# A change to a kernel

A Trainium2 kernel in raw Bass. Each change is traced through the code before it is run; then its result is given, and at the end why.

## The inputs

From the reference program:

~~~python
kernel_name = 'mk_adaln_d1_jaxref_r8_71baa8'
_drawn_inputs = setup_inputs
def setup_inputs(seed: int=0):
    np.random.seed(seed)
    _w = jnp.asarray
    def _L0_attn_setup():
        import jax, jax.numpy as jnp
        import numpy as np
        HIDDEN = 256
        KEY = 256
        EPS = 1e-05
        key = jax.random.key(seed)
        k1, k2, k3 = jax.random.split(key, 3)
        B, S = (4, 256)
        x = jax.random.normal(k1, (B, S, HIDDEN), dtype=jnp.float32)
        bq = 1.0 / np.sqrt(HIDDEN)
        qkv = jax.random.uniform(k2, (HIDDEN, KEY * 3), minval=-bq, maxval=bq, dtype=jnp.float32)
        bo = 1.0 / np.sqrt(KEY)
        o_proj = jax.random.uniform(k3, (KEY, HIDDEN), minval=-bo, maxval=bo, dtype=jnp.float32)
        gamma = jnp.ones((HIDDEN,), dtype=jnp.float32)
        beta = jnp.zeros((HIDDEN,), dtype=jnp.float32)
        return {'x': x, 'qkv': qkv, 'o_proj': o_proj, 'gamma': gamma, 'beta': beta}
    _L0_attn_in = _L0_attn_setup()
    def _L0_ffn_setup():
        import jax, jax.numpy as jnp
        import numpy as np
        TOP_K = 4
        key = jax.random.key(seed)
        ks = jax.random.split(key, 8)
        B, S, D, E, H, HS = (2, 256, 256, 16, 128, 512)
        scaled = lambda k, shape, fan: jax.random.normal(k, shape, jnp.float32) * fan ** (-0.5)
        return {'x': jax.random.normal(ks[0], (B, S, D), jnp.float32), 'w_router': scaled(ks[1], (D, E), D), 'we1': scaled(ks[2], (E, D, H), D), 'we3': scaled(ks[3], (E, D, H), D), 'we2': scaled(ks[4], (E, H, D), H), 'ws1': scaled(ks[5], (D, HS), D), 'ws3': scaled(ks[6], (D, HS), D), 'ws2': scaled(ks[7], (HS, D), HS)}
    _L0_ffn_in = _L0_ffn_setup()
    _L0_c = _w((lambda *s: np.random.randn(*s).astype(np.float32) * 0.05)(2, 256))
    _L0_wmod = _w((lambda *s: np.random.randn(*s).astype(np.float32) * 0.05)(256, 6 * 256) * 256 ** (-0.5))
    _d = {'L0_attn_x': _L0_attn_in['x'], 'L0_attn_qkv': _L0_attn_in['qkv'], 'L0_attn_o_proj': _L0_attn_in['o_proj'], 'L0_attn_gamma': _L0_attn_in['gamma'], 'L0_attn_beta': _L0_attn_in['beta'], 'L0_ffn_w_router': _L0_ffn_in['w_router'], 'L0_ffn_we1': _L0_ffn_in['we1'], 'L0_ffn_we3': _L0_ffn_in['we3'], 'L0_ffn_we2': _L0_ffn_in['we2'], 'L0_ffn_ws1': _L0_ffn_in['ws1'], 'L0_ffn_ws3': _L0_ffn_in['ws3'], 'L0_ffn_ws2': _L0_ffn_in['ws2'], 'L0_c': _L0_c, 'L0_wmod': _L0_wmod}
    _x0 = _d['L0_attn_x']
    _d['L0_attn_x'] = jax.random.normal(jax.random.fold_in(jax.random.key(seed), 1), (2, 1024, 256), dtype=_x0.dtype)
    del _x0
    return _d
def setup_inputs(seed=0):
    import zlib
    import numpy as np
    out = dict(_drawn_inputs(seed))
    spreads = {'L0_attn_gamma': (1.0, 0.6), 'L0_attn_beta': (0.0, 0.8)}
    factors = {'L0_attn_qkv': 5.127,
     'L0_attn_o_proj': 5.288,
     'L0_ffn_w_router': 3.585,
     'L0_ffn_we1': 3.366,
     'L0_ffn_we3': 3.273,
     'L0_ffn_we2': 3.227,
     'L0_ffn_ws1': 7.321,
     'L0_ffn_ws3': 6.899,
     'L0_ffn_ws2': 6.845}
    for name, (base, spread) in spreads.items():
        noise = np.random.default_rng([zlib.crc32(name.encode()), seed]).standard_normal(out[name].shape)
        drawn = base * np.exp(spread * noise) if base else spread * noise
        out[name] = jnp.asarray(drawn.astype(out[name].dtype))
    for name, factor in factors.items():
        out[name] = (out[name] * factor).astype(out[name].dtype)
    return out
~~~

## The kernel

This version passes the check below. Parts that the changes do not touch are left out, as marked.

~~~python
from contextlib import ExitStack
import concourse.bass as bass
from concourse import mybir
F32 = mybir.dt.float32
F32R = mybir.dt.float32r
ALU = mybir.AluOpType
ACT = mybir.ActivationFunctionType
AX = mybir.AxisListType
P = 128
D = 256
DC = D // P
B, S = 2, 1024
T = B * S
NT = S // P
TILES = B * NT
E = 16
TOPK = 4
H = 128
HS = 512
SH = HS // H
EX = SH + E
TB = 512
NB = T // TB
BT = TB // P
EPS = 1e-5
BANK = 512
MASKED = -1e30
GATE_FLOOR = 0.25
W1, W3, W2, WX = 0, D, 2 * D, 3 * D
UN = 4
NG = EX // UN
PEELED = 3
FIRST = -5
LAST = TILES
KEY_SLOTS = NT + 2
SPLIT_MM = 3
EARLY, MID = 11, 16
def slot_of(t):
    return t if t < KEY_SLOTS else t - KEY_SLOTS
def key_runs(first, end):
    runs = []
    for t in range(first, end):
        if runs and slot_of(t) == runs[-1][1] + runs[-1][2]:
            runs[-1][2] += 1
        else:
            runs.append([t - first, slot_of(t), 1])
    return runs
def units_of(t):
    row, i = divmod(t, NT)
    first = row * UNITS + (i if i < BT else BT + 2 * (i - BT))
    return [(first + n // BT, n, min(BT, i + 1 - n)) for n in range(0, i + 1, BT)]
UNITS = BT + 2 * (NT - BT)
PT_RING = 3
ROUTE = NT + 3
def tile_of_unit(u):
    row, v = divmod(u, UNITS)
    return row * NT + (v if v < BT else BT + (v - BT) // 2)
R_SHIFTED = NT + 1
R_ROW = R_SHIFTED + 15
def adaln_block(nc, x, qkv, o_proj, gamma, beta, w_router, we1, we3, we2, ws1, ws3, ws2, c_in, wmod, out):
    cw_dram = nc.dram_tensor("cw_rows", (EX, T), F32, kind="Internal").ap()
    ctx = ExitStack()
    with ctx:
        def sb(name, shape, dt=F32):
            return ctx.enter_context(nc.sbuf_tensor(name, shape, dt))
        def sem(name):
            return ctx.enter_context(nc.semaphore(name))
        w_raw = sb("w_raw", [P, EX, WX])
        h2T_hi = sb("h2T_hi", [P, DC, T], F32R)
        h2T_lo = sb("h2T_lo", [P, DC, T], F32R)
# ... lines 71 to 73 left out
        gate_b = sb("gate_b", [P, NB, D])
# ... lines 75 to 94 left out
        def r_part(at, n):
            return rpool[:, at:at + n]
        KS = KEY_SLOTS * P
        V_HI, Q_HI, V_LO, Q_LO = 0, KEY_SLOTS * D, KEY_SLOTS * D + 2 * D, 2 * KEY_SLOTS * D + 2 * D
# ... lines 99 to 110 left out
        def vq(v0, q0, t):
            at = v0 + slot_of(t) * D
            apart = q0 + t % 2 * D - at
            return r_part(at, 2 * apart).rearrange("p (two x) -> p two x", two=2)[:, :, 0:D]
# ... lines 115 to 117 left out
        G_HI, G_LO = V_HI + (NT - 2) * D, V_LO + (NT - 2) * D
# ... lines 119 to 121 left out
        def f_part(at, n):
            return fpool[:, at:at + n]
# ... lines 124 to 145 left out
        h2f = stage[:, 2048:2560].rearrange("p (s c t) -> p s c t", s=2, c=DC)
# ... lines 147 to 155 left out
        ps = ctx.enter_context(nc.psum_tensor("ps", [P, 8, BANK], F32))
        X0, Y0, Y1, TR = 4, 6, 7, 6
        def score_banks(t):
            return ps[:, 2 * (t % 2):2 * (t % 2) + 2, :].rearrange("p b n -> p (b n)")[:, 0:(t % NT + 1) * P]
        def pv_out(t):
            if t == TILES - 1:
                return ps[:, Y1, 0:D]
            if NT <= t < NT + 2:
                return ps[:, 2 * (t % 2), BANK - D:BANK]
            return ps[:, 2 * (t % 2) + 1, 0:D]
# ... lines 166 to 176 left out
        s_const, s_ones, s_siluc, s_silub, s_gt, s_wt_mm, s_wt_a, s_wt_d = (sem(n) for n in (
            "const", "ones", "siluc", "silub", "gate_chain", "wT_mm", "wT_act", "wT_dve"))
        s_mod1_mm, s_ga_mm, s_cols_mm, s_gb_mm = (sem(n) for n in ("mod1_mm", "gate_a_mm", "mod_cols_mm", "gate_b_mm"))
        s_mod1, s_ga_raw, s_ga, s_cols, s_gb_raw = (sem(n) for n in (
            "mod1", "gate_a_raw", "gate_a", "mod_cols", "gate_b_raw"))
        s_gb = sem("gate_b")
        s_wr0 = sem("router_pad_zeroed")
        s_table, s_eps = sem("act_table"), sem("eps")
# ... lines 185 to 188 left out
        tl = {n: sem("t_" + n) for n in (
            "bn1", "stat1", "u", "h", "bn2", "stat2", "xlo", "negmax", "vqlo", "ptlo", "rinv", "x1", "bn3", "stat3",
            "hlo",
            "eps1", "rstd1", "eps2", "rstd2", "shift2", "rmul", "resid", "eps3", "rstd3", "shift3", "z2",
            "xT", "vq", "scores", "pT", "h2T", "pv",
            "xn", "xf", "xhi", "exp", "vqhi", "pthi", "h2f", "hhi")}
        def done(eng, stage_, t):
            if t >= 0:
                eng.wait_ge(tl[stage_], t + 1)
# ... lines 198 to 206 left out
        def load_weights(eng, first, end, sem_):
            for c in range(DC):
                rows = slice(c * P, (c + 1) * P)
                for w, at in ((we1, W1), (we3, W3)):
                    eng.dma_start(w_raw[:, first:end, at + c * P:at + (c + 1) * P],
                                  w[first - SH:end - SH, rows, :].rearrange("e p h -> p e h")).then_inc(sem_, 16)
            eng.dma_start(w_raw[:, first:end, W2:WX],
                          we2[first - SH:end - SH].rearrange("e p d -> p e d")).then_inc(sem_, 16)
        block = ctx.enter_context(nc.Block())
        @block.sync
        def _(sp):
            with nc.allow_non_contiguous_dma(reason="small column loads"):
                sp.dma_start(cols[:, 2:2 + B, :], c_in.rearrange("b (c p) -> p b c", p=P)).then_inc(s_ld_c, 16)
            def token_tile(t):
                done(sp, "resid", t - 4)
                sp.dma_start(x_in[:, t % 4, :], x_t[t // NT, t % NT]).then_inc(s_x[t % 4], 16)
# ... lines 223 to 248 left out
            sp.wait_ge(s_cols_mm, 1)
            sp.wait_ge(s_gb_mm, 2)
            load_weights(sp, MID, EX, s_ld_w2)
            for t in range(10, TILES):
                token_tile(t)
            def weights(b, e, k, n):
                if not (isinstance(n, int) and n < 2):
                    sp.wait_ge(s_g, n - 2 + 1)
                row = cw_dram[e:e + 1, :] if isinstance(e, int) else cw_dram[bass.ds(e, 1), :]
                cut = row[:, b * TB:(b + 1) * TB] if isinstance(b, int) else row[:, bass.ds(b * TB, TB)]
                sp.dma_start(cwb[:, k % 2, :], cut.broadcast_to((P, TB))).then_inc(s_cwb[k % 2], 16)
            def store(b):
                sp.wait_ge(s_final, b + 1)
                dst = out_t[b] if isinstance(b, int) else out_t[bass.ds(b, 1)].rearrange("a p t d -> (a p) t d")
                sp.dma_start(dst, y_out).then_inc(s_out, 16)
            def group(b, g):
                for k in range(UN):
                    e = g * UN + k
                    weights(b, e, k, b * EX + e)
# ... lines 268 to 276 left out
            done(sp, "pT", B * UNITS - 1)
            done(sp, "hlo", TILES - 1)
            load_weights(sp, EARLY, MID, s_ld_w3)
            sp.wait_ge(s_cwst, 16)
# ... lines 281 to 302 left out
            sp.wait_ge(s_out, 16 * (NB + 1))
        @block.gpsimd
        def _(pool):
            nc.gpsimd.memset(eps[:], EPS).then_inc(s_eps, 1)
            nc.gpsimd.memset(ident[:], 1.0).then_inc(s_const, 1)
            nc.gpsimd.memset(mask_raw, 0.0).then_inc(s_const, 1)
            nc.gpsimd.memset(minus_half[:], -0.5).then_inc(s_const, 1)
            nc.gpsimd.memset(shared_row[:], 1.0 / (TOPK + 1)).then_inc(s_const, 1)
            nc.gpsimd.memset(wr_raw, 0.0).then_inc(s_wr0, 1)
            pool.wait_ge(s_const, 4)
            pool.wait_ge(s_eps, 1)
            nc.gpsimd.affine_select(out=ident[:], in_=ident[:], compare_op=ALU.is_equal, fill=0.0, base=0,
                                    pattern=[[-1, P]], channel_multiplier=1).then_inc(s_const, 1)
            nc.gpsimd.affine_select(out=mask_raw, in_=mask_raw, compare_op=ALU.is_ge, fill=MASKED,
                                    base=0, pattern=[[-1, P]], channel_multiplier=1).then_inc(s_const, 1)
            def inverse_std(n, t, read_by):
                v, r = veps[:, n - 1, t % 4:t % 4 + 1], rstd[:, n - 1, t % 4:t % 4 + 1]
                done(pool, f"stat{n}", t)
                nc.gpsimd.tensor_tensor(v, mv[:, n - 1, t % 4, 1:2], eps[:], ALU.add).then_inc(tl[f"eps{n}"], 1)
                done(pool, f"eps{n}", t)
                done(pool, read_by, t - 4)
                nc.gpsimd.tensor_tensor(r, v, minus_half[:], ALU.pow).then_inc(tl[f"rstd{n}"], 1)
            def mean_shift(n, t):
                done(pool, f"rstd{n}", t)
                nc.gpsimd.tensor_scalar(shift[:, n - 1, t % 4:t % 4 + 1], mv[:, n - 1, t % 4, 0:1],
                                        rstd[:, n - 1, t % 4:t % 4 + 1], -1.0, ALU.mult, ALU.mult
                                        ).then_inc(tl[f"shift{n}"], 1)
            def norm_of_h(t):
                inverse_std(2, t, "xn")
                mean_shift(2, t)
            def residual(t):
                done(pool, "h", t)
                if t % NT == 0:
                    pool.wait_ge(s_ga, t // NT + 1)
                nc.gpsimd.tensor_tensor(x1[:, t, :], h[:, t % 2, :], mod[:, t // NT, 2 * D:3 * D], ALU.mult
                                        ).then_inc(tl["rmul"], 1)
                done(pool, "rmul", t)
                nc.gpsimd.tensor_tensor(x1[:, t, :], x1[:, t, :], x_in[:, t % 4, :], ALU.add
                                        ).then_inc(tl["resid"], 1)
            def norm2(t):
                inverse_std(3, t, "z2")
                mean_shift(3, t)
                done(pool, "shift3", t)
                done(pool, "h2T", t - 2)
                nc.gpsimd.tensor_scalar(z2[:, t % 2, :], x1[:, t, :], rstd[:, 2, t % 4:t % 4 + 1],
                                        shift[:, 2, t % 4:t % 4 + 1], ALU.mult, ALU.add).then_inc(tl["z2"], 1)
            def split_lo(e, k, n):
                pool.wait_ge(s_whi, n + 1)
                src = w_raw[:, e, :] if isinstance(e, int) else w_raw[:, bass.ds(e, 1), :].rearrange("p a w -> p (a w)")
                pool.nop(nofuse=True)
                nc.gpsimd.tensor_tensor(w_lo[k], src, w_hi[k].bitcast(F32), ALU.subtract
                                        ).then_inc(s_wlo, 1)
            for s in range(FIRST, LAST + 1):
                if 0 <= s - 2:
                    norm2(s - 2)
                if s == LAST - 1:
                    split_lo(0, 0, 0)
                    split_lo(1, 1, 1)
                if s == LAST:
                    split_lo(2, 2, 2)
                    split_lo(3, 3, 3)
                if 0 <= s + 3 < TILES:
                    residual(s + 3)
                if s + 5 < TILES:
                    inverse_std(1, s + 5, "h")
                if 0 <= s + 4 < TILES:
                    norm_of_h(s + 4)
            def finish(b):
                pool.wait_ge(s_gated, b + 1)
                x1_b = (x1[:, b * BT:(b + 1) * BT, :] if isinstance(b, int)
                        else x1[:, bass.ds(b * BT, BT), :])
                pool.nop(nofuse=True)
                nc.gpsimd.tensor_tensor(y_out, y_out, x1_b, ALU.add).then_inc(s_final, 1)
            def group(b, g, static=False, last=False):
                for k in range(UN):
                    e = g * UN + k + 2
                    if static and e >= EX:
                        if not last:
                            split_lo(e - EX, (k + 2) % UN, b * EX + e)
                    else:
                        split_lo(e, (k + 2) % UN, b * EX + e)
            def rest(b, first=1, last=False):
                with pool.Fori(first, NG - 1) as g:
                    group(b, g)
                group(b, NG - 1, static=True, last=last)
            norm2(TILES - 1)
            for n in range(UN, UN + 2):
                split_lo(n, n % UN, n)
            group(0, 1, static=True)
            rest(0, first=2)
            group(1, 0, static=True)
            finish(0)
            with pool.Fori(1, NB - 1) as b:
                rest(b)
                group(b + 1, 0, static=True)
                finish(b)
            rest(NB - 1, last=True)
            pool.wait_ge(s_gated, NB)
            nc.gpsimd.tensor_tensor(y_out[:, 0:BT // 2, :], y_out[:, 0:BT // 2, :],
                                    x1[:, TILES - BT:TILES - BT // 2, :], ALU.add).then_inc(s_final_half[0], 1)
        @block.scalar
        def _(act):
            def load_modulation(n):
                act.dma_start(wmod_sb[:, :, 2 * n * D:2 * (n + 1) * D],
                              wmod[:, 2 * n * D:2 * (n + 1) * D].rearrange("(c p) n -> p c n", p=P)
                              ).then_inc(s_ld_wmod[n], 16)
            tables = [0]
            def load_table(func):
                act.wait_ge(s_eps, 1)
                if tables[0]:
                    act.wait_ge(s_table, tables[0])
                nc.scalar.activation(table_out[:], eps[:], func).then_inc(s_table, 1)
                tables[0] += 1
# ... lines 416 to 432 left out
            nc.scalar.activation(wqk_hi, ps[:, 6, :].rearrange("p (c d) -> p c d", c=DC), ACT.Copy,
                                 scale=D ** -0.5).then_inc(s_wqk_hi, 1)
            def wvo_copy():
                act.wait_ge(s_wvo_mm, 1)
                nc.scalar.activation(wT_sb[:, 2, :, :], ps[:, 7, :].rearrange("p (c d) -> p c d", c=DC), ACT.Copy
                                     ).then_inc(s_wvo_raw, 1)
            def wvo_split(b):
                act.wait_ge(s_wvf, b + 1)
                nc.scalar.activation(wvo_hi[:, b, :, :], wT_sb[:, b, :, :], ACT.Copy).then_inc(s_wvo_hi, 1)
            def gate_a_copy():
                act.wait_ge(s_ga_mm, 2)
                nc.scalar.activation(mod[:, 1, 2 * D:3 * D], ps[:, 3, 0:D], ACT.Copy).then_inc(s_ga_raw, 1)
            def gate_b_copy():
                act.wait_ge(s_gb_mm, 2)
                nc.scalar.activation(gate_b[:, 0:NB:2, :], ps[:, 3, :].rearrange("p (b d) -> p b d", b=B), ACT.Copy
                                     ).then_inc(s_gb_raw, 1)
            def router_weights():
                act.wait_ge(s_ld_wr, 16)
                nc.scalar.activation(wr_hi[:], wr_raw, ACT.Copy).then_inc(s_wr_hi, 1)
            def split_hi(e, k, n):
                if not (isinstance(n, int) and n < UN):
                    act.wait_ge(s_y, n - UN + 1)
                src = w_raw[:, e, :] if isinstance(e, int) else w_raw[:, bass.ds(e, 1), :].rearrange("p a w -> p (a w)")
                nc.scalar.activation(w_hi[k], src, ACT.Copy).then_inc(s_whi, 1)
            def silu_step(k, n):
                act.wait_ge(s_ab, n + 1)
                if not (isinstance(n, int) and n < 2):
                    act.wait_ge(s_glo, n - 2 + 1)
                else:
                    done(act, "resid", TILES - 1)
                nc.scalar.activation(act_g[:, k % 2, :], ps[:, 2 * (k % 2), :], ACT.Silu).then_inc(s_silu, 1)
            def vq_hi(t):
                done(act, "vq", t)
                done(act, "scores", t - 2)
                if t >= KEY_SLOTS:
                    done(act, "pv", NT - 1)
                nc.scalar.activation(vq(V_HI, Q_HI, t), ps[:, Y1, :].rearrange("p (two x) -> p two x", two=2),
                                     ACT.Copy).then_inc(tl["vqhi"], 1)
            setup_part = {-2: [wvo_copy], -1: [lambda: vq_hi(0)], 0: [gate_a_copy], 2: [gate_b_copy],
                          3: [lambda: wvo_split(1), router_weights]}
            def router_exp(row):
                act.wait_ge(s_rt, row * R_ROW + R_SHIFTED)
                nc.scalar.activation(cw, cw, ACT.Exp).then_inc(s_rexp, 1)
            def cw_evac(row):
                act.wait_ge(s_cwT_mm, row + 1)
                nc.scalar.activation(cwT, ps[0:E, TR:TR + 2, :].rearrange("p b n -> p (b n)"), ACT.Copy
                                     ).then_inc(s_cwT, 1)
            def norm2_hi(t):
                done(act, "h2T", t)
                done(act, "hlo", t - 2)
                if t == 0:
                    act.wait_ge(s_cols, 1)
                for c in range(DC):
                    last = nc.scalar.activation(h2f[:, t % 2, c, :], ps[:, Y0, c * P:(c + 1) * P], ACT.Identity,
                                                scale=mod_cols[:, t // NT, 1, c:c + 1],
                                                bias=mod_cols[:, t // NT, 0, c:c + 1])
                last.then_inc(tl["h2f"], 1)
                done(act, "h2f", t)
                nc.scalar.activation(h2T_hi[:, :, t * P:(t + 1) * P], h2f[:, t % 2, :, :], ACT.Copy
                                     ).then_inc(tl["hhi"], 1)
            for s in range(FIRST, LAST + 1):
                for part in setup_part.get(s, ()):
                    part()
                if s == LAST:
                    silu_step(0, 0)
                t = s - 1
# ... lines 499 to 532 left out
                if 0 < s + 1 < TILES:
                    vq_hi(s + 1)
                if s == -2:
                    wvo_split(0)
# ... lines 537 to 551 left out
                if s == ROUTE + 2:
                    router_exp(0)
                if s == LAST - 2:
                    act.wait_ge(s_ld_w, 10 * 16)
                    done(act, "vqlo", TILES - 1)
                    split_hi(0, 0, 0)
                    split_hi(1, 1, 1)
                if s == LAST - 1:
                    split_hi(2, 2, 2)
                    split_hi(3, 3, 3)
                    load_table(ACT.Silu)
            def g_hi_step(k, n):
                act.wait_ge(s_g, n + 1)
                if not (isinstance(n, int) and n < 2):
                    act.wait_ge(s_y, n - 2 + 1)
                nc.scalar.activation(g_hi[:, k % 2, :], act_g[:, k % 2, :], ACT.Copy).then_inc(s_ghi, 1)
            def evac(b):
                act.wait_ge(s_y, b * EX + EX)
                if not (isinstance(b, int) and b == 0):
                    act.wait_ge(s_yT_mm, b)
                nc.scalar.activation(yT[:, 0, :], ps[:, 4, :], ACT.Copy).then_inc(s_ya, 1)
            def group(b, g, static=False, evac_of=None, last=False):
                for k in range(UN):
                    n = b * EX + (g * UN + k)
                    silu_step(k, n)
                    e = g * UN + k + 2
                    if static and e >= EX:
                        if not last:
                            split_hi(e - EX, (k + 2) % UN, n + 2)
                    else:
                        split_hi(e, (k + 2) % UN, n + 2)
                    if k == 1 and evac_of is not None:
                        evac(evac_of)
                    g_hi_step(k, n)
            def rest(b, first=1, last=False):
                with act.Fori(first, NG - 1) as g:
                    group(b, g)
                group(b, NG - 1, static=True, last=last)
            def logits_row1():
                act.wait_ge(s_lgT_mm, 4)
                act.wait_ge(s_cwst, 16)
                nc.scalar.activation(logitsT, ps[0:E, TR:TR + 2, :].rearrange("p b n -> p (b n)"), ACT.Copy
                                     ).then_inc(s_lgT, 1)
            between = {(0, 2): lambda: norm2_hi(TILES - 1), (0, 3): logits_row1, (1, 2): lambda: router_exp(1),
                       (2, 1): lambda: cw_evac(1)}
            for g in range(PEELED):
                for k in range(UN):
# ... lines 599 to 618 left out
        def _(dve):
# ... lines 620 to 626 left out
            def k_weights():
                dve.wait_ge(s_wt_mm, 2)
                nc.vector.tensor_copy(wT_sb[:, 1, :, :], ps[:, 7, :].rearrange("p (k c) -> p k c", k=DC)
                                      ).then_inc(s_wt_d, 1)
            def modulation1(b):
                dve.wait_ge(s_mod1_mm, b + 1)
                nc.vector.tensor_copy(mod[:, b, 0:D], ps[:, b, 0:D]).then_inc(s_mod1, 1)
                nc.vector.tensor_scalar(mod[:, b, D:2 * D], ps[:, b, D:2 * D], 1.0, None, ALU.add
                                        ).then_inc(s_mod1, 1)
            gates = [0]
            def gate(dst, src, tmp):
                def then(ins):
                    gates[0] += 1
                    ins.then_inc(s_gt, 1)
# ... lines 641 to 648 left out
                return nc.vector.scalar_tensor_tensor(out=dst, in0=tmp, scalar=-1.0, in1=dst, op0=ALU.add, op1=ALU.mult)
            def gate_a(b):
                dst = mod[:, b, 2 * D:3 * D]
                if b == 0:
                    dve.wait_ge(s_ga_mm, 1)
                    gate(dst, ps[:, 2, 0:D], gate_tmp).then_inc(s_ga, 1)
                else:
                    dve.wait_ge(s_ga_raw, 1)
                    dve.wait_ge(s_ga, 1)
                    gate(dst, dst, gate_tmp).then_inc(s_ga, 1)
            def wqk_split():
                dve.wait_ge(s_wqk_hi, 1)
                nc.vector.scalar_tensor_tensor(out=wqk_lo, in0=ps[:, 6, :].rearrange("p (c d) -> p c d", c=DC),
                                               scalar=D ** -0.5, in1=wqk_hi.bitcast(F32), op0=ALU.mult,
                                               op1=ALU.subtract).then_inc(s_wqk_lo, 1)
            def wvo_gate(b):
                dve.wait_ge(s_wvo_raw, 1)
                dve.wait_ge(s_ga, b + 1)
                for c in range(DC):
                    last = nc.vector.tensor_tensor(wT_sb[:, b, c, :], wT_sb[:, 2, c, :], mod[:, b, 2 * D:3 * D],
                                                   ALU.mult)
                last.then_inc(s_wvf, 1)
            def wvo_split(b):
                dve.wait_ge(s_wvo_hi, b + 1)
                nc.vector.tensor_tensor(wvo_lo[:, b, :, :], wT_sb[:, b, :, :], wvo_hi[:, b, :, :].bitcast(F32),
                                        ALU.subtract).then_inc(s_wvo_lo, 1)
            def modulation2():
                dve.wait_ge(s_cols_mm, 1)
                for half in range(2):
                    for c in range(DC):
                        src = ps[:, 4, (half * DC + c) * B:(half * DC + c + 1) * B]
                        last = nc.vector.tensor_scalar(mod_cols[:, :, half, c], src, float(half), None, ALU.add)
                last.then_inc(s_cols, 1)
            def gate_b_chain():
                dve.wait_ge(s_gb_raw, 1)
                one, two = gate_b[:, 0:NB:2, :], gate_b[:, 1:NB:2, :]
                gate(one, one, two).then_inc(s_gb, 1)
                dve.wait_ge(s_gb, 1)
                nc.vector.tensor_copy(two, one).then_inc(s_gb, 1)
            def router_weights():
                dve.wait_ge(s_wr_hi, 1)
                nc.vector.tensor_tensor(wr_lo[:], wr_raw, wr_hi[:].bitcast(F32), ALU.subtract).then_inc(s_wr_lo, 1)
            setup_part = {-4: [lambda: modulation1(0), k_weights], -3: [wqk_split, lambda: gate_a(0), lambda: wvo_gate(0)],
                          0: [modulation2], 4: [lambda: wvo_split(1)], 5: [router_weights]}
            setup_late = {0: [lambda: modulation1(1)], 1: [lambda: gate_a(1)], 2: [lambda: wvo_gate(1)]}
            def stats(n, src, t):
                done(dve, f"stat{n}", t - 4)
                nc.vector.bn_stats(bn[:, n - 1, t % 4, :], src).then_inc(tl[f"bn{n}"], 1)
            def stats_end(n, t, *read_by):
                done(dve, f"bn{n}", t)
                for stage_ in read_by:
                    done(dve, stage_, t - 4)
                nc.vector.bn_aggr(mv[:, n - 1, t % 4, :], bn[:, n - 1, t % 4, :]).then_inc(tl[f"stat{n}"], 1)
            def x_lo(t):
                at = slot_of(t) * P
                done(dve, "xhi", t)
                nc.vector.tensor_tensor(xnT_lo[:, :, at:at + P], xf[:, t % 2, :, :],
                                        xnT_hi[:, :, at:at + P].bitcast(F32), ALU.subtract).then_inc(tl["xlo"], 1)
            def vq_lo(t):
                done(dve, "vqhi", t)
                nc.vector.tensor_tensor(vq(V_LO, Q_LO, t), ps[:, Y1, :].rearrange("p (two x) -> p two x", two=2),
                                        vq(V_HI, Q_HI, t).bitcast(F32), ALU.subtract).then_inc(tl["vqlo"], 1)
            def norm2_lo(t):
                done(dve, "hhi", t)
                nc.vector.tensor_tensor(h2T_lo[:, :, t * P:(t + 1) * P], h2f[:, t % 2, :, :],
                                        h2T_hi[:, :, t * P:(t + 1) * P].bitcast(F32), ALU.subtract
                                        ).then_inc(tl["hlo"], 1)
            chain = [0]
            def link(ins):
                chain[0] += 1
                ins.then_inc(s_rt, 1)
            def settle():
                dve.wait_ge(s_rt, chain[0])
            full = (P, NT, E)
            def route_top(row):
                lg = logits[:, row * NT:(row + 1) * NT, :]
                dve.wait_ge(s_lg_mm, row + 1)
                nc.vector.tensor_copy(lg, ps[:, Y0, 0:NT * E].rearrange("p (t e) -> p t e", e=E)).then_inc(s_lg, 1)
                dve.wait_ge(s_lg, row + 1)
                for t in range(NT):
                    link(nc.vector.max(top8[:, t, :], lg[:, t, :]))
                settle()
                dve.wait_ge(s_cwT_mm, row)
                link(nc.vector.tensor_tensor(cw, lg, top8[:, :, 0:1].broadcast_to(full), ALU.subtract))
                assert chain[0] == row * R_ROW + R_SHIFTED
            def route_select(row):
# ... lines 735 to 766 left out
            def step(k, n, slot_round, between=None):
# ... lines 768 to 776 left out
                dve.wait_ge(s_ghi, n + 1)
                if not (isinstance(n, int) and n < 2):
                    dve.wait_ge(s_y, n - 2 + 1)
                nc.vector.tensor_tensor(g_lo[:, k % 2, :], act_g[:, k % 2, :], g_hi[:, k % 2, :].bitcast(F32),
                                        ALU.subtract).then_inc(s_glo, 1)
            for s in range(FIRST, LAST + 1):
                for part in setup_part.get(s, ()):
                    part()
                t = s - 1
                if 0 <= t < TILES:
                    for u, first, n in units_of(t):
                        done(dve, "pthi", u)
                        nc.vector.tensor_tensor(pT_lo[:, u % PT_RING, 0:n * P], ps[:, X0 + u % 2, 0:n * P],
                                                pT_hi[:, u % PT_RING, 0:n * P].bitcast(F32), ALU.subtract
                                                ).then_inc(tl["ptlo"], 1)
                a, c = s + 5, s + 4
# ... lines 793 to 798 left out
                if 0 <= c < TILES:
# ... lines 800 to 804 left out
                    nc.vector.scalar_tensor_tensor(out=h[:, c % 2, :], in0=x_in[:, c % 4, :],
                                                   scalar=mv[:, 0, c % 4, 0:1], in1=mod[:, c // NT, D:2 * D],
                                                   op0=ALU.subtract, op1=ALU.mult).then_inc(tl["u"], 1)
                t = s
                if 0 <= t < TILES:
# ... lines 810 to 813 left out
                if a < TILES:
                    stats_end(1, a, "u", "eps1")
                if 0 <= s + 2 < TILES and s > -1:
                    x_lo(s + 2)
                if 0 <= c < TILES:
# ... lines 819 to 825 left out
                    wvo_split(0)
                t = s - 1
                if 0 <= t < TILES:
                    done(dve, "exp", t)
                    done(dve, "x1", t - 4)
                    nc.vector.reciprocal(rinv[:, t % 4:t % 4 + 1], rowsum[:, t % 4:t % 4 + 1]
                                         ).then_inc(tl["rinv"], 1)
                if 0 <= s + 1 < TILES and s != -1:
                    vq_lo(s + 1)
                if 0 <= c < TILES:
                    done(dve, "h", c)
                    stats(2, h[:, c % 2, :], c)
                if s == LAST:
                    step(0, 0, 1, lambda: norm2_lo(TILES - 2))
                t = s - 1
                if 0 <= t < TILES:
                    done(dve, "rinv", t)
                    done(dve, "resid", t)
                    done(dve, "pv", t)
                    nc.vector.scalar_tensor_tensor(out=x1[:, t, :], in0=pv_out(t),
                                                   scalar=rinv[:, t % 4:t % 4 + 1], in1=x1[:, t, :],
                                                   op0=ALU.mult, op1=ALU.add).then_inc(tl["x1"], 1)
                if 0 <= c < TILES:
                    stats_end(2, c, "shift2")
                if 0 <= t < TILES:
                    done(dve, "x1", t)
                    stats(3, x1[:, t, :], t)
                if 0 <= s - 2 < TILES and s < LAST:
                    norm2_lo(s - 2)
                if 0 <= t < TILES:
                    stats_end(3, t, "shift3")
                for part in setup_late.get(s, ()):
                    part()
                if s == ROUTE + 1:
                    route_top(0)
                if s == ROUTE + 2:
                    route_select(0)
                if s == ROUTE + 3:
                    route_weights(0)
            def evac(b):
                dve.wait_ge(s_y, b * EX + EX)
                if not (isinstance(b, int) and b == 0):
                    dve.wait_ge(s_yT_mm, b)
                nc.vector.tensor_copy(yT[:, 1, :], ps[:, 5, :]).then_inc(s_yd, 1)
            def gated(b):
                dve.wait_ge(s_yT_mm, b + 1)
                if not (isinstance(b, int) and b == 0):
                    dve.wait_ge(s_out, b * 16)
                g_b = gate_b[:, b:b + 1, :] if isinstance(b, int) else gate_b[:, bass.ds(b, 1), :]
                nc.vector.tensor_tensor(y_out, ps[:, TR:TR + 2, :].rearrange("p k (t d) -> p (k t) d", d=D),
                                        g_b.broadcast_to((P, BT, D)), ALU.mult).then_inc(s_gated, 1)
            def group(b, g, evac_of=None):
                for k in range(UN):
                    between = (lambda: evac(evac_of)) if k == 1 and evac_of is not None else None
                    step(k, b * EX + (g * UN + k), b * (EX // 2) + (g * 2 + (k // 2 + 1)), between)
            def rest(b, first=1):
                with dve.Fori(first, NG) as g:
                    group(b, g)
            between = {(0, 2): lambda: norm2_lo(TILES - 1)}
            after = {(2, 1): gate_b_chain, (1, 0): lambda: route_top(1), (1, 1): lambda: route_select(1),
                     (1, 2): lambda: route_weights(1)}
            for g in range(PEELED):
                for k in range(UN):
# ... lines 889 to 891 left out
                        after[g, k]()
            rest(0, first=PEELED)
            dve.wait_ge(s_cwst, 32)
            group(1, 0, evac_of=0)
            gated(0)
            with dve.Fori(1, NB - 1) as b:
                rest(b)
                group(b + 1, 0, evac_of=b)
                gated(b)
            rest(NB - 1)
            evac(NB - 1)
            dve.wait_ge(s_out, (NB - 1) * 16)
            for half in range(2):
                rows = slice(half * BT // 2, (half + 1) * BT // 2)
                dve.wait_ge(s_yT_mm, NB + half)
                nc.vector.tensor_tensor(y_out[:, rows, :], ps[:, TR + half, :].rearrange("p (t d) -> p t d", d=D),
                                        gate_b[:, NB - 1:NB, :].broadcast_to((P, BT // 2, D)), ALU.mult
                                        ).then_inc(s_gated, 1)
            dve.wait_ge(s_gated, NB + 1)
            nc.vector.tensor_tensor(y_out[:, rows, :], y_out[:, rows, :], x1[:, TILES - BT // 2:TILES, :], ALU.add
                                    ).then_inc(s_final_half[1], 1)
        @block.tensor
        def _(pe):
            def split3(dst, w, x_, first, last):
                nc.tensor.matmul(dst, w[0], x_[0], start=first, stop=False)
                nc.tensor.matmul(dst, w[0], x_[1], start=False, stop=False)
                return nc.tensor.matmul(dst, w[1], x_[0], start=False, stop=last)
            WARM_UP = 10
            def modulation(dst, n0, n1, b):
                for c in range(DC):
                    last = nc.tensor.matmul(dst, silu_b[:, b, c, :], wmod_sb[:, c, n0:n1], start=(c == 0),
                                            stop=(c == DC - 1))
                return last
            pe.wait_ge(s_const, 6)
            for _ in range(WARM_UP):
                nc.tensor.transpose(ps[:, 3, 0:P], ident[:], ident[:])
            pe.wait_ge(s_silub, 2)
            pe.wait_ge(s_ld_wmod[0], 16)
            modulation(ps[:, 0, :], 0, 2 * D, 0).then_inc(s_mod1_mm, 1)
            pe.wait_ge(s_ld_qkv, 16)
            for m, bank in ((0, 6), (1, 7), (2, 5)):
                for k in range(DC):
                    for c in range(DC):
                        last = nc.tensor.transpose(ps[:, bank, k * D + c * P:k * D + (c + 1) * P],
                                                   qkv_sb[:, c, m * D + k * P:m * D + (k + 1) * P], ident[:])
                last.then_inc(s_wt_mm, 1)
            pe.wait_ge(s_wt_a, 1)
            pe.wait_ge(s_wt_d, 1)
            for c in range(DC):
                for k in range(DC):
                    last = nc.tensor.matmul(ps[:, 6, c * D:(c + 1) * D], wT_sb[:, 0, k, c * P:(c + 1) * P],
                                            wT_sb[:, 1, k, :], start=(k == 0), stop=(k == DC - 1))
            last.then_inc(s_wqk_mm, 1)
            pe.wait_ge(s_ld_wmod[1], 16)
            modulation(ps[:, 2, 0:D], 2 * D, 3 * D, 0).then_inc(s_ga_mm, 1)
            pe.wait_ge(s_wt_a, 2)
            pe.wait_ge(s_ld_o, 16)
            for c in range(DC):
                for k in range(DC):
                    last = nc.tensor.matmul(ps[:, 7, c * D:(c + 1) * D], wT_sb[:, 2, k, c * P:(c + 1) * P],
                                            o_sb[:, k, :], start=(k == 0), stop=(k == DC - 1))
            last.then_inc(s_wvo_mm, 1)
            def modulation1():
                pe.wait_ge(s_silub, 4)
                modulation(ps[:, 1, :], 0, 2 * D, 1).then_inc(s_mod1_mm, 1)
            def gate_a():
                modulation(ps[:, 3, 0:D], 2 * D, 3 * D, 1).then_inc(s_ga_mm, 1)
            def modulation2():
                pe.wait_ge(s_ld_wmod[2], 16)
                for half in range(2):
                    for m in range(DC):
                        n0 = (3 + half) * D + m * P
                        for c in range(DC):
                            last = nc.tensor.matmul(ps[:, 4, (half * DC + m) * B:(half * DC + m + 1) * B],
                                                    wmod_sb[:, c, n0:n0 + P], silu_c[:, :, c],
                                                    start=(c == 0), stop=(c == DC - 1))
                last.then_inc(s_cols_mm, 1)
            def gate_b():
                pe.wait_ge(s_ga_raw, 1)
                for b in range(B):
                    modulation(ps[:, 3, b * D:(b + 1) * D], 5 * D, 6 * D, b).then_inc(s_gb_mm, 1)
            def project(t):
                done(pe, "xlo", t)
                done(pe, "vqlo", t - 1)
                if t % NT == 0:
                    pe.wait_ge(s_wvo_lo, t // NT + 1)
                tok = slice(slot_of(t) * P, (slot_of(t) + 1) * P)
                for c in range(DC):
                    split3(ps[:, Y1, 0:D], (xnT_hi[:, c, tok], xnT_lo[:, c, tok]),
                           (wvo_hi[:, t // NT, c, :], wvo_lo[:, t // NT, c, :]), c == 0, c == DC - 1)
                for m in range(DC):
                    for c in range(DC):
                        last = split3(ps[:, Y1, D + m * P:D + (m + 1) * P],
                                      (wqk_hi[:, c, m * P:(m + 1) * P], wqk_lo[:, c, m * P:(m + 1) * P]),
                                      (xnT_hi[:, c, tok], xnT_lo[:, c, tok]), c == 0, c == DC - 1)
                last.then_inc(tl["vq"], 1)
            setup_part = {-1: [modulation1, gate_a, lambda: project(0)], 0: [modulation2], 1: [gate_b]}
            def transpose_back(t):
                done(pe, "z2", t)
                done(pe, "xf", min(t + 4, TILES - 1))
                done(pe, "h2f", t - 1)
                for c in range(DC):
                    last = nc.tensor.transpose(ps[:, Y0, c * P:(c + 1) * P], z2[:, t % 2, c * P:(c + 1) * P],
                                               ident[:])
                last.then_inc(tl["h2T"], 1)
            def logits_half(row, half, bank):
                pe.wait_ge(s_wr_lo, 1)
                done(pe, "hlo", row * NT + (half + 1) * BT - 1)
                tok = slice(row * S + half * TB, row * S + (half + 1) * TB)
                for c in range(DC):
                    last = split3(ps[:, bank, :], (wr_hi[:, c, :], wr_lo[:, c, :]),
                                  (h2T_hi[:, c, tok], h2T_lo[:, c, tok]), c == 0, c == DC - 1)
                last.then_inc(s_lgT_mm, 1)
            def logits_back(row):
                pe.wait_ge(s_lgT, 2 + row)
                for t in range(NT):
                    last = nc.tensor.transpose(ps[:, Y0, t * E:(t + 1) * E], logitsT[:, t * P:(t + 1) * P],
                                               ident[0:E, 0:E])
                last.then_inc(s_lg_mm, 1)
            def cw_rows(row):
                if row == 0:
                    done(pe, "h2f", TILES - 4)
                    done(pe, "vqlo", TILES - 1)
                pe.wait_ge(s_rt, (row + 1) * R_ROW)
                for t in range(NT):
                    last = nc.tensor.transpose(ps[0:E, TR + t // BT, (t % BT) * P:(t % BT + 1) * P], cw[:, t, :],
                                               ident[:])
                last.then_inc(s_cwT_mm, 1)
            def gate_up(b, k, n):
                pe.wait_ge(s_wlo, n + 1)
                if not (isinstance(n, int) and n < 2):
                    pe.wait_ge(s_up, n - 2 + 1)
                elif n == 1:
                    done(pe, "exp", TILES - 1)
                tok = slice(b * TB, (b + 1) * TB) if isinstance(b, int) else bass.ds(b * TB, TB)
                for bank, at_ in ((2 * (k % 2), W1), (2 * (k % 2) + 1, W3)):
                    if at_ == W3 and isinstance(n, int) and n == 0:
                        done(pe, "x1", TILES - 2)
                    for c in range(DC):
                        cols_ = slice(at_ + c * P, at_ + (c + 1) * P)
                        last = split3(ps[:, bank, :], (w_hi[k][:, cols_], w_lo[k][:, cols_]),
                                      (h2T_hi[:, c, tok], h2T_lo[:, c, tok]), c == 0, c == DC - 1)
                last.then_inc(s_ab, 1)
            for s in range(FIRST, LAST + 1):
                for part in setup_part.get(s, ()):
                    part()
                t = s - 1
# ... lines 1039 to 1053 left out
                if 0 <= t < TILES:
# ... lines 1055 to 1064 left out
                    for first in range(0, i + 1, BT):
# ... lines 1066 to 1070 left out
                        for off, slot, n in key_runs(row0 + first, row0 + end):
                            masked = own and first + off + n == end
                            keys = slice(slot * P, (slot + n) * P)
                            for c in range(DC):
                                last = split3(dst[:, off * P:(off + n) * P], (qT_hi[:, t % 2, c, :], qT_lo[:, t % 2, c, :]),
                                              (xnT_hi[:, c, keys], xnT_lo[:, c, keys]), c == 0,
                                              c == DC - 1 and not masked)
                        if own:
                            last = nc.tensor.matmul(dst[:, (i - first) * P:(i - first + 1) * P], ident_r[:], mask_r[:],
# ... lines 1080 to 1082 left out
                if 0 <= t < TILES:
                    done(pe, "xn", t)
                    done(pe, "xf", t - 1)
                    done(pe, "h2f", t - 5)
                    if t == 0:
                        pe.wait_ge(s_wqk_lo, 1)
# ... lines 1089 to 1094 left out
                if 0 < s + 1 < TILES:
                    project(s + 1)
                if s == LAST - 1:
                    cw_rows(0)
                if 0 <= s - 2 < TILES and s < LAST - 1:
                    transpose_back(s - 2)
                if s == LAST:
                    gate_up(0, 1, 1)
                    transpose_back(s - 2)
                t = s - 1
                if 0 <= t < TILES:
# ... lines 1106 to 1121 left out
                    last.then_inc(tl["pv"], 1)
                if s == LAST - 1:
                    pe.wait_ge(s_cwT, 1)
                    transpose_back(s - 2)
                    done(pe, "exp", TILES - 2)
                    gate_up(0, 0, 0)
                if s == ROUTE + 1:
                    done(pe, "h2f", s - 2)
                    logits_back(0)
            def down(k, n, first=False, final=False, drained=None):
                pe.wait_ge(s_glo, n + 1)
                if drained is not None:
                    pe.wait_ge(s_ya, drained)
                    pe.wait_ge(s_yd, drained)
                for c in range(DC):
                    cols_ = slice(W2 + c * P, W2 + (c + 1) * P)
                    last = split3(ps[:, 4 + c, :], (w_hi[k][:, cols_], w_lo[k][:, cols_]),
                                  (g_hi[:, k % 2, :], g_lo[:, k % 2, :]), first, final)
                last.then_inc(s_y, 1)
            def turn_back(b):
                pe.wait_ge(s_ya, b + 1)
                pe.wait_ge(s_yd, b + 1)
                if not (isinstance(b, int) and b == 0):
                    pe.wait_ge(s_gated, b)
                for j in range(BT):
                    for c in range(DC):
                        last = nc.tensor.transpose(
                            ps[:, TR + j // 2, (j % 2) * D + c * P:(j % 2) * D + (c + 1) * P],
                            yT[:, c, j * P:(j + 1) * P], ident[:])
                    if (isinstance(b, int) and b == NB - 1 and j == 1) or j == BT - 1:
                        last.then_inc(s_yT_mm, 1)
            def head(b, before):
                for k in range(UN):
                    n = b * EX + k
                    gate_up(b, k, n)
                    if k >= 2:
                        down(k - 2, n - 2, first=(k == 2), drained=before + 1)
                    else:
                        down(k + 2, n - 2, final=(k == 1))
                turn_back(before)
            def rest(b, first=1):
                with pe.Fori(first, NG) as g:
                    for k in range(UN):
                        n = b * EX + (g * UN + k)
                        gate_up(b, k, n)
                        down((k + 2) % UN, n - 2)
            def logits_row1():
                pe.wait_ge(s_cwT, 1)
                done(pe, "h2f", TILES - 1)
                for half in range(2):
                    logits_half(1, half, TR + half)
# ... lines 1173 to 1192 left out
_INS = ['L0_attn_x', 'L0_attn_qkv', 'L0_attn_o_proj', 'L0_attn_gamma', 'L0_attn_beta', 'L0_ffn_w_router',
        'L0_ffn_we1', 'L0_ffn_we3', 'L0_ffn_we2', 'L0_ffn_ws1', 'L0_ffn_ws3', 'L0_ffn_ws2', 'L0_c', 'L0_wmod']
_OUTS = [((B, S, D), 'float32')]
def kernel(**inputs):
# ... lines 1197 to 1202 left out
    for name in _INS:
        a = _np.ascontiguousarray(inputs[name])
        arrays[f"in_{name}_dram"] = a
        args.append(nc.dram_tensor(f"in_{name}_dram", a.shape, _mybir.dt.from_np(a.dtype), kind="ExternalInput").ap())
    for i, (shape, dtype) in enumerate(_OUTS):
        dt = _mybir.dt.from_np(_np.dtype(dtype))
        args.append(nc.dram_tensor(f"out_{i}_dram", shape, dt, kind="ExternalOutput").ap())
# ... lines 1210 to 1213 left out
~~~

## The check

Each version is built for the chip and then run in the instruction-level simulator with its race detector on. The run must end, and the outputs must be finite and agree with the reference within bounds. A version can fail by a data race, a semaphore race, a deadlock, NaN or inf, wrong values, a read of memory that it has not written, or a refusal by the build. The simulator fills memory that was never written with NaN and refuses most reads of bytes that still belong to an earlier tile.

## Change 1, to the kernel above

~~~diff
--- before.py
+++ after.py
@@ -468,7 +468,7 @@
                     done(act, "pv", NT - 1)
                 nc.scalar.activation(vq(V_HI, Q_HI, t), ps[:, Y1, :].rearrange("p (two x) -> p two x", two=2),
                                      ACT.Copy).then_inc(tl["vqhi"], 1)
-            setup_part = {-2: [wvo_copy], -1: [lambda: vq_hi(0)], 0: [gate_a_copy], 2: [gate_b_copy],
+            setup_part = {-2: [wvo_copy], -1: [gate_a_copy, lambda: vq_hi(0)], 2: [gate_b_copy],
                           3: [lambda: wvo_split(1), router_weights]}
             def router_exp(row):
                 act.wait_ge(s_rt, row * R_ROW + R_SHIFTED)
@@ -916,7 +916,7 @@
                 nc.tensor.matmul(dst, w[0], x_[0], start=first, stop=False)
                 nc.tensor.matmul(dst, w[0], x_[1], start=False, stop=False)
                 return nc.tensor.matmul(dst, w[1], x_[0], start=False, stop=last)
-            WARM_UP = 10
+            WARM_UP = 14
             def modulation(dst, n0, n1, b):
                 for c in range(DC):
                     last = nc.tensor.matmul(dst, silu_b[:, b, c, :], wmod_sb[:, c, n0:n1], start=(c == 0),
@@ -966,10 +966,9 @@
                                                     wmod_sb[:, c, n0:n0 + P], silu_c[:, :, c],
                                                     start=(c == 0), stop=(c == DC - 1))
                 last.then_inc(s_cols_mm, 1)
-            def gate_b():
+            def gate_b(b):
                 pe.wait_ge(s_ga_raw, 1)
-                for b in range(B):
-                    modulation(ps[:, 3, b * D:(b + 1) * D], 5 * D, 6 * D, b).then_inc(s_gb_mm, 1)
+                modulation(ps[:, 3, b * D:(b + 1) * D], 5 * D, 6 * D, b).then_inc(s_gb_mm, 1)
             def project(t):
                 done(pe, "xlo", t)
                 done(pe, "vqlo", t - 1)
@@ -985,7 +984,7 @@
                                       (wqk_hi[:, c, m * P:(m + 1) * P], wqk_lo[:, c, m * P:(m + 1) * P]),
                                       (xnT_hi[:, c, tok], xnT_lo[:, c, tok]), c == 0, c == DC - 1)
                 last.then_inc(tl["vq"], 1)
-            setup_part = {-1: [modulation1, gate_a, lambda: project(0)], 0: [modulation2], 1: [gate_b]}
+            setup_part = {-1: [modulation1, gate_a, lambda: project(0)], 0: [lambda: gate_b(0), lambda: gate_b(1), modulation2]}
             def transpose_back(t):
                 done(pe, "z2", t)
                 done(pe, "xf", min(t + 4, TILES - 1))
~~~

### Trace

1. The hunks, in order.
   - ACT `setup_part`: `gate_a_copy` moves from s = 0 to s = -1, ahead of `vq_hi(0)`. It touches PSUM bank 3, `mod[:, 1, 2D:3D]`, `s_ga_mm` and `s_ga_raw`.
   - `WARM_UP` goes from 10 to 14: four more transposes into `ps[:, 3, 0:P]`.
   - `gate_b` becomes `gate_b(b)`, one modulation per call. It touches bank 3, `wmod_sb[:, c, 5D:6D]`, `silu_b` and `s_gb_mm`.
   - PE `setup_part`: both `gate_b` calls move from s = 1 to s = 0, ahead of `modulation2`. `modulation2` touches bank 4, `wmod_sb[:, c, 3D:5D]`, `s_ld_wmod[2]` and `s_cols_mm`.

2. Can the ACT move close a cycle? `gate_a_copy` waits `act.wait_ge(s_ga_mm, 2)`. Increment 1 is in the PE prologue; increment 2 comes from `gate_a` at PE s = -1. PE runs `modulation1, gate_a, project(0)` there. `vq_hi(0)` already waits for `done(act, "vq", 0)`, which `project(0)` raises after `gate_a` on the same queue. ACT at s = -1 therefore already needed `gate_a`, and the earlier wait adds no dependency. `modulation1` waits `s_silub` 4, whose producer is left out, but that need existed through the same `vq` wait. No cycle arises.

3. Does the early copy touch `mod` or bank 3 wrongly? The first DVE user of `mod[:, 1, 2D:3D]`, `gate_a(1)` in `setup_late` s = 1, waits `s_ga_raw` 1. On bank 3, the next PE writer is `gate_b(0)`, which waits `pe.wait_ge(s_ga_raw, 1)`. Read and overwrite stay ordered, and no bank collision appears.

4. Warm-up: all 14 transposes read `ident` after `pe.wait_ge(s_const, 6)` and write bank 3 in the PE queue, where matmuls complete in program order. `gate_a` later starts its group in that bank with `start=(c == 0)`. Harmless.

5. Is bank 3 free for `gate_b` at s = 0? `score_banks(0)` is columns 0:128 of bank 0. `score_banks(1)` is 256 columns of bank 2. `pv_out(0)` is bank 1. `pv_out(1)` is bank 3, with t = s - 1, so at s = 2. ACT's `gate_b_copy` still runs at the start of its s = 2 after `s_gb_mm` 2. The waits in front of the PV matmuls are left out, but reader and next writer keep their places. The two groups use columns 0:D and D:2D one after the other; clearing the bank's written bits by the second start does not change the first group's finished data.

6. Semaphore count: two calls each raise `s_gb_mm` once, total 2. `gate_b_copy` and SP's `sp.wait_ge(s_gb_mm, 2)` are met. SP also waits `s_cols_mm` 1 before `load_weights(sp, MID, EX, s_ld_w2)`, so that load still follows both users of `wmod_sb`.

7. Are `gate_b`'s operands loaded? It reads `wmod_sb[:, c, 5 * D:6 * D]`. `load_modulation(n)` writes columns `2 * n * D:2 * (n + 1) * D`: n = 0 gives 0:512, n = 1 gives 512:1024, n = 2 gives 1024:1536. Columns 1280:1536 belong to load 2, which increments `s_ld_wmod[2]`.

8. Which wait orders that read? On PE, the prologue waits `s_ld_wmod[0]` and `s_ld_wmod[1]`; the only printed wait on `s_ld_wmod[2]` is the first line of `modulation2`. Before, `modulation2` ran at s = 0 and `gate_b` at s = 1, so the wait preceded it in the queue. Now PE at s = 0 runs `gate_b(0)`, `gate_b(1)` and only then `modulation2`; neither `gate_b` call waits on the load.

9. Could another wait cover it? `s_ga_raw` comes from ACT's copy of bank 3, which depends on load 1 through `gate_a`. ACT issued load 2, but issuing is not landing. The Trainium skill's DMA page says DMAs through one engine or queue are not ordered in completion, and that only the full semaphore increment shows the data landed; load 1's semaphore proves nothing of load 2. In the printed lines nothing joins load 2 to these matmuls.

10. Weighing: the DMA write of `wmod_sb[:, :, 4D:6D]` and PE's read of 5D:6D are unordered on every schedule. The load may well land in time by the clock, so a read of unwritten bytes is only possible, while the missing order is certain. The other moves close. The forecast is a data race on `wmod_sb`, met at `gate_b(0)`.

Verdict before the run: it fails with a data race (chance of passing: 5 in 100).

### Result

The version failed with a data race.

~~~text
RaceCondition: Single-core race (core 0)
READ(w_raw) without proper synchronization with prior op WRITE(w_raw) that updates ld_wmod2 to 16, but this READ only waited on ld_wmod2 >= 0. The prior op is SDMA packets on HWDGE queue of Activation (qActDynamicHW) engines 0,1,2,3,4,5,6,7,8,9,10,11,12,13,14,15 (#3 on engine 0).
Prior Instruction I-1177 : ACT DMACopy out=[dt.float32@w_raw_set+13056:[[15360, 128], [1536, 2], [1, 512]]] in=[dt.float32@in_L0_wmod_dram_set+1024:[[1536, 128], [196608, 2], [1, 512]]] queue=qActDynamicHW mode=Copy oob_is_err=True cce_op=AluOpType.bypass single_packet=False ant_dge_precooked=True  update:S[ld_wmod2]+=16
Current Instruction I-3510 :  PE Matmult wait:S[gate_a_raw]>=1 out=[dt.float32@ps_set+1536:[[4096, 128], [1, 256]]] in=[dt.float32@w_raw_set+13312:[[15360, 128], [1, 256]], dt.float32@fpool_set+3584:[[4096, 128], [1, 128]]] start_tensor_calc=True stop_tensor_calc=False tile_size=(128, 128) tile_position=(0, 0) 
~~~

## Trying a fix

Steps 7 and 8 found this fault: I-3510 is the first matmul of `gate_b(0)`, reading `wmod_sb` from column 1280, and I-1177 is load 2, writing from column 1024. It waits on `gate_a_raw` only. A repair must put the `s_ld_wmod[2]` wait ahead of both modulations; inside `gate_b` it holds wherever the part is placed.

~~~diff
--- before.py
+++ after.py
@@ -968,4 +968,5 @@
                 last.then_inc(s_cols_mm, 1)
             def gate_b(b):
+                pe.wait_ge(s_ld_wmod[2], 16)
                 pe.wait_ge(s_ga_raw, 1)
                 modulation(ps[:, 3, b * D:(b + 1) * D], 5 * D, 6 * D, b).then_inc(s_gb_mm, 1)
~~~

Each `gate_b` call now waits for the full count of 16 that load 2 raises, so the read of columns 1280:1536 follows the write. `modulation2` waited for the same count at the same s = 0, so no new cycle arises, and no semaphore count changes. The remaining risk is a second fault behind this one: bank 3 against left-out lines, though `pv_out(1)` writes it only at s = 2 and the `s_ga_raw` wait guards the copy. Chance of passing: 90 in 100.

The patched version passed the check.

The pass confirms that waiting for load 2's full count inside `gate_b` closes the race, and no second fault showed; the patched version was not run on a chip. The patch cures the fault and keeps all of the change. The wait in `gate_b(1)` and the one in `modulation2` now repeat it and add no order. No other printed place needs mending.

## Why change 1 failed

The deciding rule comes from the checker's message and the Trainium skill's DMA page: a DMA's data has landed only at the full semaphore increment, so a wait for that count, in the read's own queue or through another engine's semaphore, orders the read; here `gate_b(0)` had neither. In the starting kernel `modulation2` ran at s = 0 and `gate_b` at s = 1, so one wait in the same queue protected both. A chip has the same missing order; whether it would read stale bytes depends on when the load lands.

The trace in hindsight. Step 8 decided it, after step 7 placed columns 5D:6D in load 2; both steps hold. The result also settles step 9's question whether `s_ga_raw` could cover the load: the checker names that wait as the matmul's own and still finds no order.

Step 10 left a read of unwritten bytes as possible; the race was what the run reported. Steps 2 and 5 rested partly on left-out lines, namely the producer of `s_silub` and the waits in front of the PV matmuls; neither bears on this fault. The patched version passed with the ACT move, the longer warm-up and both early `gate_b` calls in place, which agrees with steps 2 to 6, though no run tested any of those hunks alone.

To carry over. When a change reorders setup calls on one engine, list the waits inside each call and check whether a call moved forward relied on a wait inside the one it now precedes. For a DMA's data, check column range by column range which load's wait covers the read.
